# Self-attention value and output projections moved from plain fp32 matmuls to three-term split f32r products, with the SBUF overlays and semaphores this needs

A Trainium2 kernel in raw Bass, reviewed for correctness before it was run.

## The reference

~~~python
import numpy as np
import jax
import jax.numpy as jnp
def _softmax(x, axis=-1):
    return jax.nn.softmax(x, axis=axis)
def _gelu(x):
    return jax.nn.gelu(x, approximate=True)
def _silu(x):
    return jax.nn.silu(x)
def _sigmoid(x):
    return jax.nn.sigmoid(x)
def _layernorm(x, axis=-1, eps=1e-05):
    m = jnp.mean(x, axis=axis, keepdims=True)
    v = jnp.var(x, axis=axis, keepdims=True)
    return (x - m) / jnp.sqrt(v + eps)
def _scatter_add(tgt, idx, src, axis=0):
    return tgt.at[idx].add(src)
def _segment_sum(src, seg, n):
    return jax.ops.segment_sum(src, seg, n)
kernel_name = 'mk_perceiver_d1_seqx_r2_258c3a'
def setup_inputs(seed: int=0):
    np.random.seed(seed)
    _w = jnp.asarray
    def _rec_inputs():
        import jax
        import jax.numpy as jnp
        _rk = jax.random.key(seed)
        x = 7.22e-05 + 1 * jax.random.normal(jax.random.fold_in(_rk, 1), (16, 64, 512), jnp.float32)
        _lenS = 64 - jax.random.randint(jax.random.fold_in(_rk, 7), (16,), 0, max(1, 64 // 4) + 1, jnp.int32)
        _lenS2 = 1601 - jax.random.randint(jax.random.fold_in(_rk, 8), (16,), 0, max(1, 1601 // 4) + 1, jnp.int32)
        _ctx_1024P = jax.random.normal(jax.random.fold_in(_rk, 11), (16, 16, 512), jnp.float32)
        _ctx_1024c = jax.random.dirichlet(jax.random.fold_in(_rk, 511), 0.3 * jnp.ones((16,), jnp.float32), (16, 1601))
        _ctx_1024t = jnp.einsum('bsk,bkd->bsd', _ctx_1024c, _ctx_1024P)
        _ctx_1024t = _ctx_1024t * jax.lax.rsqrt(jnp.mean(jnp.square(_ctx_1024t)) + 1e-12) * 0.953939
        ctx_1024 = 4.13588e-05 + 0.999923 * (_ctx_1024t + 0.3 * jax.random.normal(jax.random.fold_in(_rk, 611), (16, 1601, 512), jnp.float32))
        _validS = jnp.arange(64)[None, :] < _lenS[:, None]
        _validS2 = jnp.arange(1601)[None, :] < _lenS2[:, None]
        _causal = jnp.tril(jnp.ones((64, 64), dtype=bool))
        mask_BxSxS2_ik1 = jnp.where(jnp.broadcast_to(_validS2[:, None, :], (16, 64, 1601)), 1, 0).astype(jnp.int32)
        return (x, ctx_1024, mask_BxSxS2_ik1)
    x, ctx_1024, mask_BxSxS2_ik1 = _rec_inputs()
    def _L0_xattn_setup():
        import jax, jax.numpy as jnp
        import numpy as np
        NEG = -9000000000000000.0
        EPS = 1e-05
        key = jax.random.key(seed)
        k1, k2, k3, k4 = jax.random.split(key, 4)
        B, S, D = (4, 1024, 512)
        q = jax.random.normal(k1, (B, S, D), dtype=jnp.float32)
        k = jax.random.normal(k2, (B, S, D), dtype=jnp.float32)
        v = jax.random.normal(k3, (B, S, D), dtype=jnp.float32)
        mask = jax.random.randint(k4, (B, S, S), 0, 2, dtype=jnp.int32)
        gamma = jnp.ones((D,), dtype=jnp.float32)
        beta = jnp.zeros((D,), dtype=jnp.float32)
        return {'q': q, 'k': k, 'v': v, 'mask': mask, 'gamma': gamma, 'beta': beta}
    _L0_xattn_all = _L0_xattn_setup()
    _L0_xattn_in = {k: v for k, v in _L0_xattn_all.items() if k in ('gamma', 'beta')}
    del _L0_xattn_all
    def _L0_attn_setup():
        import jax, jax.numpy as jnp
        import numpy as np
        B, S, H = (8, 1024, 512)
        key = jax.random.key(seed)
        k1, k2, k3 = jax.random.split(key, 3)
        x = jax.random.normal(k1, (B, S, H), dtype=jnp.float32)
        W_qkv = jax.random.normal(k2, (3 * H, H), dtype=jnp.float32) / np.sqrt(H)
        W_out = jax.random.normal(k3, (H, H), dtype=jnp.float32) / np.sqrt(H)
        return {'x': x, 'W_qkv': W_qkv, 'W_out': W_out}
    _L0_attn_all = _L0_attn_setup()
    _L0_attn_in = {k: v for k, v in _L0_attn_all.items() if k in ('W_qkv', 'W_out')}
    del _L0_attn_all
    def _L0_ffn_setup():
        import jax, jax.numpy as jnp
        import numpy as np
        HIDDEN = 512
        NUM_EXPERTS = 8
        TOP_K = 2
        FFN = 2048
        BATCH, SEQ = (4, 1024)
        key = jax.random.key(seed)
        k_x, k_r, k_w1, k_w2 = jax.random.split(key, 4)
        x = jax.random.normal(k_x, (BATCH, SEQ, HIDDEN), dtype=jnp.float32)
        router_w = jax.random.normal(k_r, (NUM_EXPERTS, HIDDEN), dtype=jnp.float32) * (1.0 / np.sqrt(HIDDEN))
        lim = float(np.sqrt(6.0 / (FFN + HIDDEN)))
        expert_w1 = jax.random.uniform(k_w1, (NUM_EXPERTS, FFN, HIDDEN), dtype=jnp.float32, minval=-lim, maxval=lim)
        expert_w2 = jax.random.uniform(k_w2, (NUM_EXPERTS, HIDDEN, FFN), dtype=jnp.float32, minval=-lim, maxval=lim)
        return {'x': x, 'router_w': router_w, 'expert_w1': expert_w1, 'expert_w2': expert_w2}
    _L0_ffn_all = _L0_ffn_setup()
    _L0_ffn_in = {k: v for k, v in _L0_ffn_all.items() if k in ('router_w', 'expert_w1', 'expert_w2')}
    del _L0_ffn_all
    return {'x': x, 'ctx_1024': ctx_1024, 'mask_BxSxS2_ik1': mask_BxSxS2_ik1, 'L0_xattn_gamma': _L0_xattn_in['gamma'], 'L0_xattn_beta': _L0_xattn_in['beta'], 'L0_attn_W_qkv': _L0_attn_in['W_qkv'], 'L0_attn_W_out': _L0_attn_in['W_out'], 'L0_ffn_router_w': _L0_ffn_in['router_w'], 'L0_ffn_expert_w1': _L0_ffn_in['expert_w1'], 'L0_ffn_expert_w2': _L0_ffn_in['expert_w2']}
def reference(x, ctx_1024, mask_BxSxS2_ik1, L0_xattn_gamma, L0_xattn_beta, L0_attn_W_qkv, L0_attn_W_out, L0_ffn_router_w, L0_ffn_expert_w1, L0_ffn_expert_w2):
    import jax
    import jax.numpy as jnp
    def _L0_xattn_ref(q, k, v, mask, gamma, beta):
        import jax, jax.numpy as jnp
        import numpy as np
        NEG = -9000000000000000.0
        EPS = 1e-05
        d_k = q.shape[-1]
        logits = jnp.einsum('bsd,btd->bst', q, k) / jnp.sqrt(jnp.asarray(d_k, q.dtype))
        logits = jnp.where(mask == 0, jnp.asarray(NEG, logits.dtype), logits)
        attn = jax.nn.softmax(logits, axis=-1)
        x = jnp.einsum('bst,btd->bsd', attn, v)
        mu = jnp.mean(x, axis=-1, keepdims=True)
        var = jnp.mean(jnp.square(x - mu), axis=-1, keepdims=True)
        xhat = (x - mu) * jax.lax.rsqrt(var + EPS)
        return xhat * gamma + beta
    def _L0_attn_ref(x, W_qkv, W_out):
        import jax, jax.numpy as jnp
        import numpy as np
        B, S, H = (8, 1024, 512)
        h = x.shape[-1]
        scale = 1.0 / np.sqrt(h).astype(np.float32)
        y = jnp.einsum('bsh,oh->bso', x, W_qkv).reshape(*x.shape, 3)
        q, k, v = (y[..., 0], y[..., 1], y[..., 2])
        scores = jnp.einsum('bqh,bkh->bqk', q, k) * scale
        attn = jax.nn.softmax(scores, axis=-1)
        ctx = jnp.einsum('bqk,bkh->bqh', attn, v)
        out = jnp.einsum('bsh,oh->bso', ctx, W_out)
        return out
    def _L0_ffn_ref(x, router_w, expert_w1, expert_w2):
        import jax, jax.numpy as jnp
        import numpy as np
        HIDDEN = 512
        NUM_EXPERTS = 8
        TOP_K = 2
        FFN = 2048
        BATCH, SEQ = (4, 1024)
        B, S, D = x.shape
        xf = x.reshape(-1, D)
        scores = xf @ router_w.T
        top_v, top_i = jax.lax.top_k(scores, TOP_K)
        routing_w = jax.nn.softmax(top_v, axis=-1)
        out = jnp.zeros_like(xf)
        for e in range(NUM_EXPERTS):
            w_e = jnp.sum(jnp.where(top_i == e, routing_w, 0.0), axis=-1)
            h = jax.nn.gelu(xf @ expert_w1[e].T, approximate=False)
            out = out + h @ expert_w2[e].T * w_e[:, None]
        return out.reshape(B, S, D)
    x = x + _L0_xattn_ref(_layernorm(x, axis=-1), ctx_1024, ctx_1024, mask_BxSxS2_ik1, L0_xattn_gamma, L0_xattn_beta)
    x = x + _L0_attn_ref(_layernorm(x, axis=-1), L0_attn_W_qkv, L0_attn_W_out)
    x = x + _L0_ffn_ref(_layernorm(x, axis=-1), L0_ffn_router_w, L0_ffn_expert_w1, L0_ffn_expert_w2)
    return x
_drawn_inputs = setup_inputs
def setup_inputs(seed=0):
    import zlib
    import numpy as np
    out = dict(_drawn_inputs(seed))
    spreads = {'L0_xattn_gamma': (1.0, 0.2), 'L0_xattn_beta': (0.0, 0.1)}
    factors = {}
    for name, (base, spread) in spreads.items():
        noise = np.random.default_rng([zlib.crc32(name.encode()), seed]).standard_normal(out[name].shape)
        drawn = base * np.exp(spread * noise) if base else spread * noise
        out[name] = jnp.asarray(drawn.astype(out[name].dtype))
    for name, factor in factors.items():
        out[name] = (out[name] * factor).astype(out[name].dtype)
    return out
~~~

## The kernel before

This version passed the check below.

Parts that the change does not touch are left out, as marked.

~~~python
from contextlib import ExitStack
import concourse.bass as bass
from concourse import mybir
ALU = mybir.AluOpType
ACT = mybir.ActivationFunctionType
AX = mybir.AxisListType
F32 = mybir.dt.float32
F32R = mybir.dt.float32r
I32 = mybir.dt.int32
P = 128
BATCH, SEQ, D = 16, 64, 512
T = 1601
TILES = BATCH * SEQ // P
KC = D // P
BLK = 512
CHUNKS = -(-T // P)
T_REST = T - (CHUNKS - 1) * P
NBLK = -(-T // BLK)
EXPERTS, FFN = 8, 2048
FB = FFN // BLK
FC = FFN // P
WB, WBLK = 2 * FB, KC * BLK
TOP_K = 2
TOKENS = TILES * P
SLOTS = (TOP_K * TOKENS + EXPERTS * (P - 1)) // P
ROOM = TOKENS // P
PLACES = EXPERTS * ROOM + 1
SCALE = float(D) ** -0.5
EPS = 1e-5
MASKED = -9000000000000000.0
LIMIT = 2.0 ** 53
HUGE = 3.0e38
GUESS = float(0x5F3759DF)
NEWTON = 3
C_ID, C_TRI, C_ONE, C_ME, C_SPARE, C_EXP = 0, P, 2 * P, 3 * P, 3 * P + 1, 3 * P + 2
C_ROOM = C_EXP + EXPERTS
C_SLOT = C_ROOM + EXPERTS
C_END = C_SLOT + SLOTS * EXPERTS
LOADED_TURNED = 1
SUM_ORDER = [NBLK - 1] + list(range(LOADED_TURNED, NBLK - 1)) + list(range(LOADED_TURNED))
TURN_ORDER = [NBLK - 1] + list(range(LOADED_TURNED, NBLK - 1))
FILLS_BLK = {b: 2 * KC if b < NBLK - 1 else 2 for b in TURN_ORDER}
FIRST_FILL = {b: 1 + sum(FILLS_BLK[c] for c in TURN_ORDER[:n]) for n, b in enumerate(TURN_ORDER)}
QK_FILLS = 1 + sum(FILLS_BLK.values())
P_FILLS = -(-CHUNKS // 4)
FILLS = QK_FILLS + P_FILLS
BANKS = 3
# ... lines 48 to 70 left out
class Steps:
    def __init__(self, engine, semaphore):
        self.engine, self.semaphore, self.before, self.n = engine, semaphore, 0, 0
    def then_next(self, instruction):
        instruction.then_inc(self.semaphore, 1)
        self.n += 1
        self.engine.wait_ge(self.semaphore, self.before + self.n)
    def enter(self, turn, per_turn):
        self.start = self.before + self.n
        self.before, self.n, self.per_turn = turn * per_turn + self.start, 0, per_turn
# ... lines 81 to 83 left out
def build(nc, x, ctx_in, ctx_turned, mask, gamma, beta, w_qkv, w_out, w_router, w1, w2, consts, acc):
    tokens_x = nc.dram_tensor("tokens_x", (TOKENS + P, D), F32, kind="Internal").ap()
    slots_m = nc.dram_tensor("slots_m", (PLACES * P, 2), F32, kind="Internal").ap()
    with ExitStack() as stack:
        def sb(name, shape, dt=F32):
            return stack.enter_context(nc.sbuf_tensor(name, shape, dt))
        def sem(name):
            return stack.enter_context(nc.semaphore(name))
        res = sb("res", [P, TILES * D])
        cst = sb("cst", [P, C_END])
        small = sb("small", [P, 64])
        route = sb("route", [P, 1100])
        zeros = sb("zeros", [P, D])
        nobody = sb("nobody", [P, PLACES, 2])
        with nc.sbuf_tensor("arena", [P, 44358 + 2 * KC * T_REST], F32) as arena:
            pass
        with nc.sbuf_tensor("before_w", [P, 13312], F32), nc.sbuf_tensor("w_raw_space", [P, WB, WBLK], F32) as w_raw_space:
            pass
        low_space = sb("low_space", [P, 12288], F32R)
        rows_space = sb("rows_space", [P, 2 * D])
        w_low = sb("w_low", [P, WB, WBLK], F32R)
        h_parts = sb("h_parts", [P, 2, FC, P], F32R)
        hid = sb("hid", [P, FFN])
        yb_space = sb("yb_space", [P, 2 * D])
        sb("gap", [P, 384])
        mid_space = sb("mid_space", [P, 6144], F32R)
        def view(at, *dims):
            n = 1
            for d in dims:
# ... lines 113 to 126 left out
        slot_no = cst[:, C_SLOT:C_END].rearrange("p (s e) -> p s e", e=EXPERTS)
        ctxb = [view(i * 2 * CHUNKS * D, 2, CHUNKS, D) for i in range(2)]
        ctxT = [view(26624 + i * 4096, 2, KC, BLK) for i in range(2)]
        ctxT_rest = view(44358, 2, KC, T_REST)
        mask_sb = arena[:, 34816:34816 + T].bitcast(I32)
        bound = arena[:, 36418:36418 + T]
        prob = arena[:, 38020:38020 + T]
        probT = view(39622, CHUNKS, P)
        xqT = [view(41286 + i * D, KC, P) for i in range(2)]
        xq = arena[:, 42310:42310 + D]
        att = arena[:, 42822:42822 + D]
        gam = arena[:, 43334:43334 + D]
        bet = arena[:, 43846:43846 + D]
        wqkv_sb = view(0, 3, KC, D)
        wo_sb = view(6144, KC, D)
        rw_sb = view(12288, KC, EXPERTS)
        SELF = 29696
        xn = [arena[:, SELF + i * D:SELF + (i + 1) * D] for i in range(2)]
        xnT = [view(SELF + (2 + i) * D, KC, P) for i in range(2)]
        qT = [view(SELF + (4 + i) * D, KC, P) for i in range(2)]
        kT = [view(SELF + (6 + i) * D, KC, P) for i in range(2)]
        vv = [arena[:, SELF + (8 + i) * D:SELF + (9 + i) * D] for i in range(2)]
        xr = [arena[:, SELF + (10 + i) * D:SELF + (11 + i) * D] for i in range(2)]
        cT = view(SELF + 12 * D, KC, P)
        xrT = view(SELF + 13 * D, KC, P)
        pr = [arena[:, SELF + 14 * D + i * P:SELF + 14 * D + (i + 1) * P] for i in range(2)]
        prT = arena[:, SELF + 14 * D + 2 * P:SELF + 14 * D + 3 * P]
        xg = [rows_space[:, i * D:(i + 1) * D] for i in range(2)]
        yb = [yb_space[:, i * D:(i + 1) * D] for i in range(2)]
        def flat(tensor, at_):
            return tensor[:, at_:at_ + WBLK]
        w_raw = [w_raw_space[:, b, :] for b in range(WB)]
        w_high = ([flat(low_space, 8192 + b * WBLK) for b in range(2)] + [flat(mid_space, b * WBLK) for b in range(3)]
                  + [flat(low_space, b * WBLK) for b in range(3)])
        xT_parts = [[low_space[:, 6144 + (2 * i + part) * D:6144 + (2 * i + part + 1) * D]
                     .rearrange("p (k t) -> p k t", k=KC) for part in range(2)] for i in range(2)]
        stats, mv, rstd = small[:, 0:6], small[:, 6:8], small[:, 8:9]
        var, half = small[:, 9:10], small[:, 18:19]
# ... lines 165 to 189 left out
        ps = stack.enter_context(nc.psum_tensor("ps", [P, 8 * BLK], F32))
        def bank(i, n=1):
            return ps[:, i * BLK:(i + n) * BLK]
        x_in, x1_in, x_rest_in, cst_in, gb_in = sem("x_in"), sem("x1_in"), sem("x_rest_in"), sem("cst_in"), sem("gb_in")
        ctx_here = [[sem(f"ctx_here{i}_{b}") for b in range(NBLK)] for i in range(2)]
# ... lines 195 to 198 left out
        filled = sem("filled")
        copied = {True: sem("copied_by_act"), False: sem("copied_by_dve")}
        scored = sem("scored")
        bound_ready = sem("bound_ready")
        masked = sem("masked")
        negtop_ready = sem("negtop_ready")
        exp_done = sem("exp_done")
        pv_block = sem("pv_block")
        att_read = sem("att_read")
        att_ready = sem("att_ready")
        res1 = sem("res1")
        w_in, zero_set, zero_out = sem("w_in"), sem("zero_set"), sem("zero_out")
        pr_clear = sem("pr_clear")
        xn_ready = sem("xn_ready")
        t1_done, t1_copied = sem("t1_done"), sem("t1_copied")
        q_done, q_copied = sem("q_done"), sem("q_copied")
        k_done, k_copied = sem("k_done"), sem("k_copied")
        v_done, v_copied = sem("v_done"), sem("v_copied")
        s_done, top_ready, e_done, pr_ready = sem("s_done"), sem("top_ready"), sem("e_done"), sem("pr_ready")
        pt_done, pt_copied = sem("pt_done"), sem("pt_copied")
        ct_done, ct_copied = sem("ct_done"), sem("ct_copied")
        o_done, res2 = sem("o_done"), sem("res2")
        xn2_ready = sem("xn2_ready")
        t2_done, t2_copied = sem("t2_done"), sem("t2_copied")
# ... lines 223 to 278 left out
        def _(sp):
# ... lines 280 to 321 left out
            sp.dma_start(res[:, 2 * D:].rearrange("p (t d) -> p t d", d=D),
                         x[2 * P:, :].rearrange("(t p) d -> p t d", p=P)).then_inc(x_rest_in, 16)
            load_ctx(1, 1, [0])
            with sp.Fori(1, TILES // 2) as h:
                for par in range(2):
                    p = h * 2 + par
                    load_turned(p, 0)
                    load_ctx(p, par)
            sp.wait_ge(pv_block, NBLK * (TILES - 1))
            sp.dma_start(wqkv_sb, w_qkv.rearrange("p (j k h) -> p j k h", j=3, k=KC)).then_inc(w_in, 16)
            sp.dma_start(wo_sb, w_out.rearrange("p (k h) -> p k h", k=KC)).then_inc(w_in, 16)
            sp.dma_start(rw_sb, w_router.rearrange("p (k e) -> p k e", k=KC)).then_inc(w_in, 16)
            sp.wait_ge(zero_set, 2)
            sp.dma_start(slots_m.rearrange("(s p) d -> p s d", p=P), nobody[:]).then_inc(zero_out, 16)
            sp.dma_start(tokens_x[TOKENS:TOKENS + P, :], zeros[:]).then_inc(zero_out, 16)
            sp.dma_start(acc[TOKENS:TOKENS + P, :], zeros[:]).then_inc(acc_set, 16)
            sp.wait_ge(pv_block, NBLK * TILES)
            for b in range(WB):
                load_block(sp, 0, b)
            with sp.Fori(0, TILES // 2) as h:
                for par in range(2):
                    t = h * 2 + par
# ... lines 344 to 351 left out
        def _(pool):
# ... lines 353 to 394 left out
            def fetch(i, h, par):
# ... lines 396 to 401 left out
                pool.wait_ge(m_here[par], h * 16 + 16)
                carry_pool_waits(pool, rows, 27)
                pool.indirect_dma_start(
                    out=xg[par], out_offset=None, in_=tokens_x,
# ... lines 406 to 448 left out
        def _(pe):
# ... lines 450 to 508 left out
            def pv(j, h, par):
# ... lines 510 to 518 left out
                for n, blk in enumerate(SUM_ORDER):
# ... lines 520 to 524 left out
                    for c in chunks:
                        m = P if c < CHUNKS - 1 else T_REST
                        for b in range(2):
                            mm = pe.matmul(att_ps[64 * b:64 * b + 64, :], probT[0:m, c, 64 * b:64 * b + 64],
                                           ctxb[par][0:m, b, c, :], start=(n == 0 and c == chunks[0]),
                                           stop=(n == NBLK - 1 and c == chunks[-1]))
                    mm.then_inc(pv_block, 1)
            pe.wait_ge(cst_in, 16)
            qk(0, 0, 0, -1)
            qk(1, 0, 1, 0)
            pv(0, 0, 0)
            with pe.Fori(0, TILES // 2 - 1) as h:
                for par in range(2):
                    j = h * 2 + (1 + par)
                    qk(j + 1, h + 1, par, j)
                    pv(j, h + par, 1 - par)
            pv(TILES - 1, TILES // 2 - 1, 1)
            S, TB, QB, KB, VB, MB, CB, OB = (bank(n) for n in range(8))
            def turn_first(j, par):
                pe.wait_ge(xn_ready, j + 1)
                for k in range(KC):
                    mm = pe.transpose(TB[:, k * P:(k + 1) * P], xn[par][:, k * P:(k + 1) * P], ident)
                mm.then_inc(t1_done, 1)
            def project(j, par, which, dst, copied_out, done, hcs=range(KC)):
                if 0 in hcs:
                    pe.wait_ge(t1_copied, j + 1)
                    if not isinstance(j, int) or j >= 1:
                        pe.wait_ge(copied_out, j)
                for hc in hcs:
                    for k in range(KC):
                        mm = pe.matmul(dst[:, hc * P:(hc + 1) * P], wqkv_sb[:, which, k, hc * P:(hc + 1) * P],
                                       xnT[par][:, k, :], start=(k == 0), stop=(k == KC - 1))
                if KC - 1 in hcs:
                    mm.then_inc(done, 1)
            def values(j, par):
                if not isinstance(j, int) or j >= 1:
                    pe.wait_ge(v_copied, j)
                for k in range(KC):
                    mm = pe.matmul(VB, xnT[par][:, k, :], wqkv_sb[:, 2, k, :], start=(k == 0), stop=(k == KC - 1))
                mm.then_inc(v_done, 1)
            def own_scores(j, par):
                pe.wait_ge(q_copied, j + 1)
                pe.wait_ge(k_copied, j + 1)
                if not isinstance(j, int) or j >= 1:
                    pe.wait_ge(e_done, j)
                if not isinstance(j, int):
                    pe.wait_ge(picked, j - 1)
                elif j >= 3:
# ... lines 573 to 579 left out
            def weigh(j, par):
                pe.wait_ge(pt_copied, j + 1)
                pe.wait_ge(v_copied, j + 1)
                if not isinstance(j, int) or j >= 1:
                    pe.wait_ge(ct_copied, j)
                for hc in range(KC):
                    mm = pe.matmul(CB[:, hc * P:(hc + 1) * P], vv[par][:, hc * P:(hc + 1) * P], prT,
                                   start=True, stop=True)
                mm.then_inc(ct_done, 1)
            def project_out(j):
                pe.wait_ge(ct_copied, j + 1)
                if not isinstance(j, int) or j >= 1:
                    pe.wait_ge(res2, j)
                for hc in range(KC):
                    mm = pe.matmul(OB, cT[:, hc, :], wo_sb[:, hc, :], start=(hc == 0), stop=(hc == KC - 1))
                mm.then_inc(o_done, 1)
            def turn_second(j, par, first):
                pe.wait_ge(xn2_ready, j + 1)
                pe.wait_ge(t1_copied, first)
                for k in range(KC):
                    mm = pe.transpose(TB[:, k * P:(k + 1) * P], xr[par][:, k * P:(k + 1) * P], ident)
                mm.then_inc(t2_done, 1)
            def router(j):
                pe.wait_ge(t2_copied, j + 1)
# ... lines 604 to 607 left out
            def ranks(j, par):
                pe.wait_ge(picked, j + 1)
                pe.matmul(S[:, P:P + EXPERTS], before_me, both[par], start=True, stop=False)
                pe.matmul(S[:, P:P + EXPERTS], ones, cum[par], start=False, stop=True).then_inc(rank_done, 1)
            def tile_step(j, par, front, back, back2, late=False):
                if front:
                    turn_first(j + 1, 1 - par)
# ... lines 615 to 618 left out
                if back:
                    turn_second(j - 1, 1 - par, j + 2 if front else TILES)
                turn_probs(j, par)
                if front:
# ... lines 623 to 625 left out
                    ranks(j - 2, par)
                if back:
                    router(j - 1)
                if late:
                    project_out(j)
                if front:
                    values(j + 1, 1 - par)
                if not late:
                    project_out(j)
            pe.wait_ge(w_in, 48)
            turn_first(0, 0)
            project(0, 0, 0, QB, q_copied, q_done)
            project(0, 0, 1, KB, k_copied, k_done)
            values(0, 0)
            pe.wait_ge(att_read, TILES)
            tile_step(0, 0, True, False, False)
            tile_step(1, 1, True, True, False)
            with pe.Fori(1, TILES // 2 - 1) as h:
                for par in range(2):
                    tile_step(h * 2 + par, par, True, True, True)
            tile_step(TILES - 2, 0, True, True, True, late=True)
            tile_step(TILES - 1, 1, False, True, True)
            pe.wait_ge(pos_ready, TILES - 2)
            ranks(TILES - 2, 0)
# ... lines 650 to 652 left out
            ranks(TILES - 1, 1)
            pe.matmul(bank(6)[:, 0:EXPERTS], ones, cum[TILES % 2], start=True, stop=True).then_inc(count_done, 1)
            UB, HB, YB, XB = [bank(0), bank(1), bank(2)], [bank(3), bank(4)], [bank(5), bank(6)], bank(7)
            def turn_x(i, h, par):
                pe.wait_ge(x_here[par], h * 16 + 16)
                if not isinstance(i, int) or i >= 1:
                    pe.wait_ge(x_ready, i)
                for k in range(KC):
                    mm = pe.transpose(XB[:, k * P:(k + 1) * P], xg[par][:, k * P:(k + 1) * P], ident)
                mm.then_inc(x_turned, 1)
            def product(out, rows, b, k, start, stop):
                high, low = w_high[b][:, k * BLK:(k + 1) * BLK], w_low[:, b, k * BLK:(k + 1) * BLK]
                pe.matmul(out, rows[0], high, start=start, stop=False)
                pe.matmul(out, rows[0], low, start=False, stop=False)
                return pe.matmul(out, rows[1], high, start=False, stop=stop)
            def up(i, e, par, f):
                pe.wait_ge(w_ready, e * WB + (f + 1))
                if not (isinstance(i, int) and i == 0 and f < 3):
                    pe.wait_ge(gelu_done, i * FB + (f - 2))
                for k in range(KC):
                    mm = product(UB[f % 3], [part[:, k, :] for part in xT_parts[par]], f, k, k == 0, k == KC - 1)
                mm.then_inc(up_done, 1)
            def turn_h(i, f):
                pe.wait_ge(gelu_done, i * FB + (f + 1))
                if not (isinstance(i, int) and i == 0 and f < 2):
                    pe.wait_ge(h_ready, i * FB + (f - 1))
                for c in range(4):
                    mm = pe.transpose(HB[f % 2][:, c * P:(c + 1) * P], hid[:, f * BLK + c * P:f * BLK + (c + 1) * P], ident)
                mm.then_inc(h_turned, 1)
            def down(i, e, par, f):
                pe.wait_ge(h_ready, i * FB + (f + 1))
                pe.wait_ge(w_ready, e * WB + (FB + f + 1))
                for c in range(4):
                    mm = product(YB[par], [h_parts[:, part, 4 * f + c, :] for part in range(2)], FB + f, c,
                                 f == 0 and c == 0, f == FB - 1 and c == 3)
                mm.then_inc(down_done, 1)
            def slot(i, h, par, last=False):
                e = 0 if isinstance(i, int) and i == 0 else pe.value_load(
                    slot_e[0:1, bass.ds(i, 1)], min_val=0, max_val=EXPERTS - 1)
                pe.wait_ge(x_ready, i + 1)
                up(i, e, par, 0)
                up(i, e, par, 1)
                turn_h(i, 0)
# ... lines 696 to 698 left out
                turn_h(i, 2)
                if not isinstance(i, int) or i >= 2:
                    pe.wait_ge(y_ready, i - 1)
                down(i, e, par, 0)
# ... lines 703 to 719 left out
        def _(act):
# ... lines 721 to 739 left out
            p_copies(0)
            with act.Fori(0, TILES // 2 - 1) as h:
                for par in range(2):
                    j = h * 2 + (1 + par)
                    exps(j, 1 - par)
                    qk_copies(j, j + 1, par)
                    p_copies(j)
            exps(TILES - 1, 1)
            p_copies(TILES - 1)
            def copy_t1(j, par):
                act.wait_ge(t1_done, j + 1)
                if not isinstance(j, int) or j >= 2:
                    act.wait_ge(v_done, j - 1)
                act.copy(xnT[par], bank(1).rearrange("p (k t) -> p k t", k=KC)).then_inc(t1_copied, 1)
            def copy_qkv(j, par):
                for n, (done, copied_out, dst) in enumerate(((q_done, q_copied, qT), (k_done, k_copied, kT),
                                                             (v_done, v_copied, vv))):
                    act.wait_ge(done, j + 1)
                    if not isinstance(j, int) or j >= 2:
                        act.wait_ge(s_done if n < 2 else ct_done, j - 1)
                    src = bank(2 + n)
                    if n < 2:
                        src = src.rearrange("p (k t) -> p k t", k=KC)
                    act.copy(dst[par], src).then_inc(copied_out, 1)
            def own_exps(j, par):
                act.wait_ge(top_ready, j + 1)
                for b in range(2):
                    q = slice(64 * b, 64 * b + 64)
                    e = nc.scalar.activation(pr[par][q, 64 * b:64 * b + 64], bank(0)[q, 64 * b:64 * b + 64], ACT.Exp,
                                             bias=negtop[q, par:par + 1], scale=SCALE,
                                             accum_out=rowsum[q, par:par + 1])
                e.then_inc(e_done, 1)
            def gate_exp(j, par):
                act.wait_ge(picked, j + 1)
                nc.scalar.activation(ratio[par], ratio[par], ACT.Exp).then_inc(ratio_ready, 1)
            copy_t1(0, 0)
            copy_qkv(0, 0)
            act.wait_ge(pr_clear, 2)
            copy_t1(1, 1)
            own_exps(0, 0)
            copy_qkv(1, 1)
            copy_t1(2, 0)
            own_exps(1, 1)
            copy_qkv(2, 0)
            with act.Fori(1, TILES // 2 - 1) as h:
                for par in range(2):
                    j = h * 2 + par
# ... lines 787 to 797 left out
            def split_high(e, b):
                act.wait_ge(raw_here[b], e * 16 + 16)
                act.copy(w_high[b], w_raw[b]).then_inc(w_high_ready, 1)
            def expert(i):
                return act.value_load(slot_e[0:1, bass.ds(i, 1)], min_val=0, max_val=EXPERTS - 1)
            def gelu(i, f):
                act.wait_ge(up_done, i * FB + (f + 1))
                if not (isinstance(i, int) and i == 0):
                    act.wait_ge(h_turned, i * FB + (f - FB + 1))
                nc.scalar.activation(hid[:, f * BLK:(f + 1) * BLK], bank(f % 3), ACT.Gelu).then_inc(gelu_done, 1)
            def high_h(i, f):
                act.wait_ge(h_turned, i * FB + (f + 1))
                if not (isinstance(i, int) and i == 0):
                    act.wait_ge(down_done, i * FB + (f - FB + 1))
                act.copy(h_parts[:, 0, 4 * f:4 * f + 4, :], bank(3 + f % 2).rearrange("p (c t) -> p c t", c=4)
                         ).then_inc(h_high_ready, 1)
            def high_x(i, par):
                act.wait_ge(x_turned, i + 1)
                act.copy(xT_parts[par][0], bank(7).rearrange("p (k t) -> p k t", k=KC)).then_inc(x_high_ready, 1)
            def slot(i, par, last=False):
                static = isinstance(i, int)
                e = 0 if static and i == 0 else expert(i)
# ... lines 820 to 845 left out
                if not last:
                    with act.If(after > e):
                        load_block(act, after, 3)
                        split_high(after, 1)
                        act.wait_ge(down_done, i * FB + 1)
                        load_block(act, after, 4)
                high_h(i, 3)
                if not last:
                    high_x(i + 1, 1 - par)
                    with act.If(after > e):
                        for b in range(5, WB):
                            act.wait_ge(down_done, i * FB + (b - FB + 1))
                            load_block(act, after, b)
                            split_high(after, b - 3)
            for b in range(2):
                split_high(0, b)
            gate_exp(TILES - 2, 0)
            gate_exp(TILES - 1, 1)
            act.wait_ge(res1, TILES)
            for b in range(2, 5):
                split_high(0, b)
            nc.scalar.activation(small[:, 26:27], half, ACT.Gelu)
            act.wait_ge(o_done, TILES)
            high_x(0, 0)
            act.wait_ge(slot_ready, 1)
            slot(0, 0)
            slot(1, 1)
            with act.Fori(1, SLOTS // 2) as h:
                for par in range(2):
                    with act.If(in_use(act) > h * 2 + par):
                        slot(h * 2 + par, par)
            with act.If(in_use(act) > SLOTS - 1):
                slot(SLOTS - 1, 0, last=True)
        @block.vector
        def _(dve):
# ... lines 881 to 884 left out
            def rsqrt_step(v):
# ... lines 886 to 888 left out
                own.then_next(dve.tensor_tensor(rstd, rstd, half, ALU.mult))
            def moments(src):
                carry_waits(dve)
                own.then_next(dve.bn_stats(stats, src))
                carry_waits(dve)
                own.then_next(dve.bn_aggr(mv, stats))
            NORM = 2 + 2 + 3 * NEWTON
            def normalize(dst, src):
                moments(src)
                rsqrt_start(var, mv[:, 1:2])
# ... lines 899 to 901 left out
            def queries(p):
                if not isinstance(p, int) or p >= 1:
                    dve.wait_ge(filled, filled_at(p - 2 if not isinstance(p, int) or p > 1 else -1, 0))
                normalize(xq, tile_of(p)).then_inc(xq_ready, 1)
            def softmax(j, par):
# ... lines 907 to 916 left out
            def attended(j, par):
                dve.wait_ge(pv_block, j * NBLK + NBLK)
                own.then_next(dve.reciprocal(inv, rowsum[:, par:par + 1]))
                if not isinstance(j, int) or j >= 1:
                    dve.wait_ge(res1, j)
                dve.tensor_scalar(att, bank(7), inv, None, ALU.mult).then_inc(att_read, 1)
                dve.wait_ge(att_read, j + 1)
            def attended_norm(part):
                if part == 0:
                    moments(att)
# ... lines 927 to 930 left out
                if part == 2 + NEWTON:
                    dve.tensor_scalar(att, att, mv[:, 0:1], rstd, ALU.subtract, ALU.mult).then_inc(att_ready, 1)
            def copies(j, p, par, rs):
                for r in rs:
                    if not by_act(r):
                        dve.wait_ge(filled, filled_at(j, r))
                        place(dve, j, p, par, r).then_inc(copied[False], 1)
            dve.wait_ge(x_in, 16)
            queries(0)
# ... lines 940 to 975 left out
            def tops(j, par):
                dve.wait_ge(s_done, j + 1)
                for b in range(2):
                    q = slice(64 * b, 64 * b + 64)
                    own.then_next(dve.tensor_reduce(top[q, :], bank(0)[q, 64 * b:64 * b + 64], AX.X, ALU.max))
                dve.tensor_scalar(negtop[:, par:par + 1], top, -SCALE, None, ALU.mult).then_inc(top_ready, 1)
            def probs(j, par):
# ... lines 983 to 985 left out
            def copy_pt(j):
                dve.wait_ge(pt_done, j + 1)
                if not isinstance(j, int) or j >= 1:
                    dve.wait_ge(ct_done, j)
                dve.tensor_copy(prT, bank(5)[:, 0:P]).then_inc(pt_copied, 1)
            def copy_ct(j):
                dve.wait_ge(ct_done, j + 1)
                if not isinstance(j, int) or j >= 1:
                    dve.wait_ge(o_done, j)
                dve.tensor_copy(cT, bank(6).rearrange("p (k t) -> p k t", k=KC)).then_inc(ct_copied, 1)
            def copy_t2(j):
                dve.wait_ge(t2_done, j + 1)
                if not isinstance(j, int) or j >= 1:
                    dve.wait_ge(r_done, j)
                dve.tensor_copy(xrT, bank(1).rearrange("p (k t) -> p k t", k=KC)).then_inc(t2_copied, 1)
            def route_first(j, par):
                dve.wait_ge(r_done, j + 1)
                own.then_next(dve.tensor_copy(logit, bank(5)[:, P:P + EXPERTS]))
                src = logit
                for n in range(TOP_K):
                    own.then_next(dve.tensor_reduce(best[:, n:n + 1], src, AX.X, ALU.max))
                    own.then_next(dve.tensor_scalar(tmp, src, best[:, n:n + 1], -100.0, ALU.is_equal, ALU.mult))
                    own.then_next(dve.tensor_tensor(tmp, tmp, expert_no, ALU.add))
                    own.then_next(dve.tensor_reduce(low, tmp, AX.X, ALU.min))
                    own.then_next(dve.tensor_scalar(pick[par][n], tmp, low, None, ALU.is_equal))
                    if n == 0:
                        own.then_next(dve.scalar_tensor_tensor(out=logit2, in0=pick[par][0], scalar=-HUGE, in1=logit,
# ... lines 1013 to 1017 left out
            FIRST_STEPS = 1 + 5 * TOP_K + 1 + 2
            def route_second(j, par):
# ... lines 1020 to 1027 left out
                dve.wait_ge(ratio_ready, j + 1)
                own.then_next(dve.tensor_scalar(low, ratio[par], 1.0, None, ALU.add))
                own.then_next(dve.reciprocal(meta[par][:, 0, 0:1], low))
                own.then_next(dve.tensor_tensor(meta[par][:, 1, 0:1], ratio[par], meta[par][:, 0, 0:1], ALU.mult))
                dve.tensor_scalar(token, token, float(P), None, ALU.add).then_inc(pos_ready, 1)
                dve.wait_ge(pos_ready, j + 1)
            SECOND_STEPS = 1 + 4 * TOP_K + 3
            def second_norm(j, h, par):
                dve.wait_ge(o_done, j + 1)
                dve.tensor_tensor(tile_of(j), bank(7), tile_of(j), ALU.add).then_inc(res2, 1)
                dve.wait_ge(res2, j + 1)
                if not isinstance(j, int) or j >= 2:
                    dve.wait_ge(x_out[par], h * 16)
                normalize(xr[par], tile_of(j)).then_inc(xn2_ready, 1)
            def tile_step(j, h, par, front, back, back2, late=False):
                tops(j, par)
                probs(j, par)
                if back:
                    copy_t2(j - 1)
                copy_pt(j)
                if front:
                    first_norm(j + 2, par)
                copy_ct(j)
                if back2:
                    route_second(j - 2, par)
                if late:
                    second_norm(j, h, par)
                if back:
                    route_first(j - 1, 1 - par)
                if not late:
                    second_norm(j, h, par)
            own.then_next(dve.memset(cum[0], 0.0))
            own.then_next(dve.tensor_copy(token, me))
            first_norm(0, 0)
            first_norm(1, 1)
            attended(TILES - 1, 1)
            for part in range(3 + NEWTON):
                attended_norm(part)
            tile_step(0, 0, 0, True, False, False)
            tile_step(1, 0, 1, True, True, False)
            with dve.Fori(1, TILES // 2 - 1) as h:
                own.enter(h - 1, 2 * (2 + 1 + 2 * NORM + FIRST_STEPS + SECOND_STEPS))
                for par in range(2):
                    tile_step(h * 2 + par, h, par, True, True, True)
                own.leave(TILES // 2 - 2)
            for j in range(TILES - 2, TILES):
                tile_step(j, j // 2, j % 2, False, True, True, late=(j == TILES - 2))
            copy_t2(TILES - 1)
            route_second(TILES - 2, 0)
            route_first(TILES - 1, 1)
            def split_low(e, b):
                dve.wait_ge(w_high_ready, e * WB + (b + 1))
                dve.tensor_tensor(w_low[:, b, :], w_raw[b], w_high[b].bitcast(F32), ALU.subtract).then_inc(w_ready, 1)
            def low_x(i, par):
                dve.wait_ge(x_high_ready, i + 1)
                dve.tensor_tensor(xT_parts[par][1], bank(7).rearrange("p (k t) -> p k t", k=KC),
                                  xT_parts[par][0].bitcast(F32), ALU.subtract).then_inc(x_ready, 1)
            route_second(TILES - 1, 1)
            split_low(0, 0)
# ... lines 1087 to 1107 left out
            def low_h(i, f):
                dve.wait_ge(h_high_ready, i * FB + (f + 1))
                chunks = slice(4 * f, 4 * f + 4)
                dve.tensor_tensor(h_parts[:, 1, chunks, :], bank(3 + f % 2).rearrange("p (c t) -> p c t", c=4),
                                  h_parts[:, 0, chunks, :].bitcast(F32), ALU.subtract).then_inc(h_ready, 1)
            def copy_y(i, h, par):
                dve.wait_ge(down_done, i * FB + FB)
                if not isinstance(i, int) or i >= 2:
                    dve.wait_ge(added[par], h * 16)
                dve.wait_ge(gate_ready, i + 1)
                dve.tensor_scalar(yb[par], bank(5 + par), gm[par][:, 0:1], None, ALU.mult).then_inc(y_ready, 1)
            def expert(i):
                return dve.value_load(slot_e[0:1, bass.ds(i, 1)], min_val=0, max_val=EXPERTS - 1)
            def slot(i, h, par, last=False):
                static = isinstance(i, int)
                e = 0 if static and i == 0 else expert(i)
# ... lines 1124 to 1160 left out
def kernel(x, ctx_1024, mask_BxSxS2_ik1, L0_xattn_gamma, L0_xattn_beta, L0_attn_W_qkv, L0_attn_W_out,
# ... lines 1162 to 1192 left out
    args = [nc.dram_tensor(k, v.shape, mybir.dt.from_np(v.dtype), kind="ExternalInput").ap() for k, v in a.items()]
    out = nc.dram_tensor("out_0", (TOKENS + P, D), F32, kind="ExternalOutput").ap()
# ... lines 1195 to 1198 left out
~~~

## The change

The value projection and the output projection of the self-attention stage stop using fp32 matmuls and use the high/low f32r split that the expert layers already use: `rows_high*high + rows_high*low + rows_low*high`. The two weight blocks are loaded raw, rounded to a high part by ScalarE, and reduced to a low part in place by VectorE. The normalized activations and the attention context get the same split in `xn_parts` and `c_parts`. The new buffers lie over arena space that is idle in this phase, and ScalarE's first expert-weight rounding now waits until the last output projection has finished.

~~~diff
--- before.py
+++ after.py
@@ -96,8 +96,19 @@
         zeros = sb("zeros", [P, D])
         nobody = sb("nobody", [P, PLACES, 2])
         with nc.sbuf_tensor("arena", [P, 44358 + 2 * KC * T_REST], F32) as arena:
             pass
+        with ExitStack() as given_back:
+            def lay(name, shape, dt):
+                return given_back.enter_context(nc.sbuf_tensor(name, shape, dt))
+            lay("before_vo", [P, 4096], F32)
+            with nc.sbuf_tensor("vo_raw", [P, 2, WBLK], F32) as vo_raw:
+                pass
+            vo_low = lay("vo_low", [P, 2, WBLK], F32R)
+            vo_high = lay("vo_high", [P, 2, WBLK], F32R)
+            lay("before_parts", [P, 37248 - 12288], F32)
+            xn_parts = lay("xn_parts", [P, 2, 2, KC, P], F32R)
+            c_parts = lay("c_parts", [P, 2, KC, P], F32R)
         with nc.sbuf_tensor("before_w", [P, 13312], F32), nc.sbuf_tensor("w_raw_space", [P, WB, WBLK], F32) as w_raw_space:
             pass
         low_space = sb("low_space", [P, 12288], F32R)
         rows_space = sb("rows_space", [P, 2 * D])
@@ -136,19 +147,17 @@
         xq = arena[:, 42310:42310 + D]
         att = arena[:, 42822:42822 + D]
         gam = arena[:, 43334:43334 + D]
         bet = arena[:, 43846:43846 + D]
-        wqkv_sb = view(0, 3, KC, D)
-        wo_sb = view(6144, KC, D)
+        wqk_sb = view(0, 2, KC, D)
         rw_sb = view(12288, KC, EXPERTS)
         SELF = 29696
         xn = [arena[:, SELF + i * D:SELF + (i + 1) * D] for i in range(2)]
         xnT = [view(SELF + (2 + i) * D, KC, P) for i in range(2)]
         qT = [view(SELF + (4 + i) * D, KC, P) for i in range(2)]
         kT = [view(SELF + (6 + i) * D, KC, P) for i in range(2)]
         vv = [arena[:, SELF + (8 + i) * D:SELF + (9 + i) * D] for i in range(2)]
         xr = [arena[:, SELF + (10 + i) * D:SELF + (11 + i) * D] for i in range(2)]
-        cT = view(SELF + 12 * D, KC, P)
         xrT = view(SELF + 13 * D, KC, P)
         pr = [arena[:, SELF + 14 * D + i * P:SELF + 14 * D + (i + 1) * P] for i in range(2)]
         prT = arena[:, SELF + 14 * D + 2 * P:SELF + 14 * D + 3 * P]
         xg = [rows_space[:, i * D:(i + 1) * D] for i in range(2)]
@@ -206,8 +215,11 @@
         pv_block = sem("pv_block")
         att_read = sem("att_read")
         att_ready = sem("att_ready")
         res1 = sem("res1")
+        vo_in = [sem(f"vo_in{i}") for i in range(2)]
+        vo_high_ready, vo_ready = sem("vo_high_ready"), sem("vo_ready")
+        xn_high_ready, xn_parts_ready = sem("xn_high_ready"), sem("xn_parts_ready")
         w_in, zero_set, zero_out = sem("w_in"), sem("zero_set"), sem("zero_out")
         pr_clear = sem("pr_clear")
         xn_ready = sem("xn_ready")
         t1_done, t1_copied = sem("t1_done"), sem("t1_copied")
@@ -327,10 +339,11 @@
                     p = h * 2 + par
                     load_turned(p, 0)
                     load_ctx(p, par)
             sp.wait_ge(pv_block, NBLK * (TILES - 1))
-            sp.dma_start(wqkv_sb, w_qkv.rearrange("p (j k h) -> p j k h", j=3, k=KC)).then_inc(w_in, 16)
-            sp.dma_start(wo_sb, w_out.rearrange("p (k h) -> p k h", k=KC)).then_inc(w_in, 16)
+            sp.dma_start(wqk_sb, w_qkv[:, 0:2 * WBLK].rearrange("p (j k h) -> p j k h", j=2, k=KC)).then_inc(w_in, 16)
+            sp.dma_start(vo_raw[:, 0, :], w_qkv[:, 2 * WBLK:]).then_inc(vo_in[0], 16)
+            sp.dma_start(vo_raw[:, 1, :], w_out).then_inc(vo_in[1], 16)
             sp.dma_start(rw_sb, w_router.rearrange("p (k e) -> p k e", k=KC)).then_inc(w_in, 16)
             sp.wait_ge(zero_set, 2)
             sp.dma_start(slots_m.rearrange("(s p) d -> p s d", p=P), nobody[:]).then_inc(zero_out, 16)
             sp.dma_start(tokens_x[TOKENS:TOKENS + P, :], zeros[:]).then_inc(zero_out, 16)
@@ -539,8 +552,13 @@
                     qk(j + 1, h + 1, par, j)
                     pv(j, h + par, 1 - par)
             pv(TILES - 1, TILES // 2 - 1, 1)
             S, TB, QB, KB, VB, MB, CB, OB = (bank(n) for n in range(8))
+            def product(out, rows, high, low, k, start, stop):
+                high, low = high[:, k * BLK:(k + 1) * BLK], low[:, k * BLK:(k + 1) * BLK]
+                pe.matmul(out, rows[0], high, start=start, stop=False)
+                pe.matmul(out, rows[0], low, start=False, stop=False)
+                return pe.matmul(out, rows[1], high, start=False, stop=stop)
             def turn_first(j, par):
                 pe.wait_ge(xn_ready, j + 1)
                 for k in range(KC):
                     mm = pe.transpose(TB[:, k * P:(k + 1) * P], xn[par][:, k * P:(k + 1) * P], ident)
@@ -551,17 +569,21 @@
                     if not isinstance(j, int) or j >= 1:
                         pe.wait_ge(copied_out, j)
                 for hc in hcs:
                     for k in range(KC):
-                        mm = pe.matmul(dst[:, hc * P:(hc + 1) * P], wqkv_sb[:, which, k, hc * P:(hc + 1) * P],
+                        mm = pe.matmul(dst[:, hc * P:(hc + 1) * P], wqk_sb[:, which, k, hc * P:(hc + 1) * P],
                                        xnT[par][:, k, :], start=(k == 0), stop=(k == KC - 1))
                 if KC - 1 in hcs:
                     mm.then_inc(done, 1)
             def values(j, par):
                 if not isinstance(j, int) or j >= 1:
                     pe.wait_ge(v_copied, j)
+                if isinstance(j, int) and j == 0:
+                    pe.wait_ge(vo_ready, 1)
+                pe.wait_ge(xn_parts_ready, j + 1)
                 for k in range(KC):
-                    mm = pe.matmul(VB, xnT[par][:, k, :], wqkv_sb[:, 2, k, :], start=(k == 0), stop=(k == KC - 1))
+                    mm = product(VB, [xn_parts[:, par, part, k, :] for part in range(2)], vo_high[:, 0, :],
+                                 vo_low[:, 0, :], k, k == 0, k == KC - 1)
                 mm.then_inc(v_done, 1)
             def own_scores(j, par):
                 pe.wait_ge(q_copied, j + 1)
                 pe.wait_ge(k_copied, j + 1)
@@ -589,10 +611,13 @@
             def project_out(j):
                 pe.wait_ge(ct_copied, j + 1)
                 if not isinstance(j, int) or j >= 1:
                     pe.wait_ge(res2, j)
+                else:
+                    pe.wait_ge(vo_ready, 2)
                 for hc in range(KC):
-                    mm = pe.matmul(OB, cT[:, hc, :], wo_sb[:, hc, :], start=(hc == 0), stop=(hc == KC - 1))
+                    mm = product(OB, [c_parts[:, part, hc, :] for part in range(2)], vo_high[:, 1, :], vo_low[:, 1, :],
+                                 hc, hc == 0, hc == KC - 1)
                 mm.then_inc(o_done, 1)
             def turn_second(j, par, first):
                 pe.wait_ge(xn2_ready, j + 1)
                 pe.wait_ge(t1_copied, first)
@@ -631,9 +656,9 @@
                 if front:
                     values(j + 1, 1 - par)
                 if not late:
                     project_out(j)
-            pe.wait_ge(w_in, 48)
+            pe.wait_ge(w_in, 32)
             turn_first(0, 0)
             project(0, 0, 0, QB, q_copied, q_done)
             project(0, 0, 1, KB, k_copied, k_done)
             values(0, 0)
@@ -659,19 +684,15 @@
                     pe.wait_ge(x_ready, i)
                 for k in range(KC):
                     mm = pe.transpose(XB[:, k * P:(k + 1) * P], xg[par][:, k * P:(k + 1) * P], ident)
                 mm.then_inc(x_turned, 1)
-            def product(out, rows, b, k, start, stop):
-                high, low = w_high[b][:, k * BLK:(k + 1) * BLK], w_low[:, b, k * BLK:(k + 1) * BLK]
-                pe.matmul(out, rows[0], high, start=start, stop=False)
-                pe.matmul(out, rows[0], low, start=False, stop=False)
-                return pe.matmul(out, rows[1], high, start=False, stop=stop)
             def up(i, e, par, f):
                 pe.wait_ge(w_ready, e * WB + (f + 1))
                 if not (isinstance(i, int) and i == 0 and f < 3):
                     pe.wait_ge(gelu_done, i * FB + (f - 2))
                 for k in range(KC):
-                    mm = product(UB[f % 3], [part[:, k, :] for part in xT_parts[par]], f, k, k == 0, k == KC - 1)
+                    mm = product(UB[f % 3], [part[:, k, :] for part in xT_parts[par]], w_high[f],
+                                 w_low[:, f, :], k, k == 0, k == KC - 1)
                 mm.then_inc(up_done, 1)
             def turn_h(i, f):
                 pe.wait_ge(gelu_done, i * FB + (f + 1))
                 if not (isinstance(i, int) and i == 0 and f < 2):
@@ -682,9 +703,10 @@
             def down(i, e, par, f):
                 pe.wait_ge(h_ready, i * FB + (f + 1))
                 pe.wait_ge(w_ready, e * WB + (FB + f + 1))
                 for c in range(4):
-                    mm = product(YB[par], [h_parts[:, part, 4 * f + c, :] for part in range(2)], FB + f, c,
+                    mm = product(YB[par], [h_parts[:, part, 4 * f + c, :] for part in range(2)], w_high[FB + f],
+                                 w_low[:, FB + f, :], c,
                                  f == 0 and c == 0, f == FB - 1 and c == 3)
                 mm.then_inc(down_done, 1)
             def slot(i, h, par, last=False):
                 e = 0 if isinstance(i, int) and i == 0 else pe.value_load(
@@ -750,8 +772,10 @@
                 act.wait_ge(t1_done, j + 1)
                 if not isinstance(j, int) or j >= 2:
                     act.wait_ge(v_done, j - 1)
                 act.copy(xnT[par], bank(1).rearrange("p (k t) -> p k t", k=KC)).then_inc(t1_copied, 1)
+                act.wait_ge(t1_copied, j + 1)
+                act.copy(xn_parts[:, par, 0, :, :], xnT[par]).then_inc(xn_high_ready, 1)
             def copy_qkv(j, par):
                 for n, (done, copied_out, dst) in enumerate(((q_done, q_copied, qT), (k_done, k_copied, kT),
                                                              (v_done, v_copied, vv))):
                     act.wait_ge(done, j + 1)
@@ -772,8 +796,11 @@
             def gate_exp(j, par):
                 act.wait_ge(picked, j + 1)
                 nc.scalar.activation(ratio[par], ratio[par], ACT.Exp).then_inc(ratio_ready, 1)
             copy_t1(0, 0)
+            for n in range(2):
+                act.wait_ge(vo_in[n], 16)
+                act.copy(vo_high[:, n, :], vo_raw[:, n, :]).then_inc(vo_high_ready, 1)
             copy_qkv(0, 0)
             act.wait_ge(pr_clear, 2)
             copy_t1(1, 1)
             own_exps(0, 0)
@@ -856,17 +883,17 @@
                         for b in range(5, WB):
                             act.wait_ge(down_done, i * FB + (b - FB + 1))
                             load_block(act, after, b)
                             split_high(after, b - 3)
+            act.wait_ge(o_done, TILES)
             for b in range(2):
                 split_high(0, b)
             gate_exp(TILES - 2, 0)
             gate_exp(TILES - 1, 1)
             act.wait_ge(res1, TILES)
             for b in range(2, 5):
                 split_high(0, b)
             nc.scalar.activation(small[:, 26:27], half, ACT.Gelu)
-            act.wait_ge(o_done, TILES)
             high_x(0, 0)
             act.wait_ge(slot_ready, 1)
             slot(0, 0)
             slot(1, 1)
@@ -991,9 +1018,12 @@
             def copy_ct(j):
                 dve.wait_ge(ct_done, j + 1)
                 if not isinstance(j, int) or j >= 1:
                     dve.wait_ge(o_done, j)
-                dve.tensor_copy(cT, bank(6).rearrange("p (k t) -> p k t", k=KC)).then_inc(ct_copied, 1)
+                src = bank(6).rearrange("p (k t) -> p k t", k=KC)
+                own.then_next(dve.tensor_copy(c_parts[:, 0, :, :], src))
+                dve.tensor_tensor(c_parts[:, 1, :, :], src, c_parts[:, 0, :, :].bitcast(F32), ALU.subtract
+                                  ).then_inc(ct_copied, 1)
             def copy_t2(j):
                 dve.wait_ge(t2_done, j + 1)
                 if not isinstance(j, int) or j >= 1:
                     dve.wait_ge(r_done, j)
@@ -1038,8 +1068,16 @@
                 dve.wait_ge(res2, j + 1)
                 if not isinstance(j, int) or j >= 2:
                     dve.wait_ge(x_out[par], h * 16)
                 normalize(xr[par], tile_of(j)).then_inc(xn2_ready, 1)
+            def low_xn(j, par):
+                dve.wait_ge(xn_high_ready, j + 1)
+                dve.tensor_tensor(xn_parts[:, par, 1, :, :], xnT[par], xn_parts[:, par, 0, :, :].bitcast(F32),
+                                  ALU.subtract).then_inc(xn_parts_ready, 1)
+            def low_vo(n):
+                dve.wait_ge(vo_high_ready, n + 1)
+                dve.tensor_tensor(vo_low[:, n, :], vo_raw[:, n, :], vo_high[:, n, :].bitcast(F32), ALU.subtract
+                                  ).then_inc(vo_ready, 1)
             def tile_step(j, h, par, front, back, back2, late=False):
                 tops(j, par)
                 probs(j, par)
                 if back:
@@ -1047,8 +1085,10 @@
                 copy_pt(j)
                 if front:
                     first_norm(j + 2, par)
                 copy_ct(j)
+                if not isinstance(j, int) or j + 1 < TILES:
+                    low_xn(j + 1, 1 - par)
                 if back2:
                     route_second(j - 2, par)
                 if late:
                     second_norm(j, h, par)
@@ -1059,15 +1099,18 @@
             own.then_next(dve.memset(cum[0], 0.0))
             own.then_next(dve.tensor_copy(token, me))
             first_norm(0, 0)
             first_norm(1, 1)
+            low_xn(0, 0)
+            low_vo(0)
             attended(TILES - 1, 1)
             for part in range(3 + NEWTON):
                 attended_norm(part)
+            low_vo(1)
             tile_step(0, 0, 0, True, False, False)
             tile_step(1, 0, 1, True, True, False)
             with dve.Fori(1, TILES // 2 - 1) as h:
-                own.enter(h - 1, 2 * (2 + 1 + 2 * NORM + FIRST_STEPS + SECOND_STEPS))
+                own.enter(h - 1, 2 * (2 + 1 + 1 + 2 * NORM + FIRST_STEPS + SECOND_STEPS))
                 for par in range(2):
                     tile_step(h * 2 + par, h, par, True, True, True)
                 own.leave(TILES // 2 - 2)
             for j in range(TILES - 2, TILES):
~~~

## The check

The check is the build for the chip, then a run in the instruction-level simulator with its race detector on. The run must end, and the outputs must be finite and agree with the reference within bounds. The ways it can end:

A. it passes
B. a data race: two accesses to the same memory (SBUF, PSUM or DRAM) that nothing orders, a PSUM bank conflict among them
C. a semaphore race: a wait that different increments can meet, or an increment or clear that is not ordered with a wait and can change what the wait sees
D. deadlock or hang: instructions wait on each other for ever, whether the build finds the cycle, the simulator stops, or the run times out
E. NaN or inf turns up in an output or on the way
F. wrong values: finite, but they differ from the reference by more than the check allows
G. a read of memory that was never written or still holds another tile's data, or an access out of bounds
H. the build refuses the kernel: no space, an operand or instruction that the hardware rules do not allow, or a check of the builder such as low-precision accumulation
I. the chip stops the program with an error

## The review, before the run

**Overlays (words from the arena base).**
- `wqk_sb` is 0–4096, `vo_raw` and `vo_low` are 4096–8192, `vo_high` is 8192–12288, and `rw_sb` starts at 12288.
- `xn_parts` is 37248–39296, right after `prT` ends at 37248. `c_parts` is 39296–40320.
- The nested allocations are released in LIFO order and all sizes are multiples of 64 bytes. `vo_raw` and `vo_low` therefore coincide exactly, as `w_raw_space` and `w_low` already do.

**Old owners of these bytes.**
- 0–12288 lies in `ctxb[0]`, last read by pv(6). The loads follow `sp.wait_ge(pv_block, NBLK * (TILES - 1))`, and ACT writes `vo_high` only after `vo_in`.
- `xn_parts` covers the tail of `bound` and the head of `prob`. Its first write follows `t1_done`, which PE raises after pv(7). ACT has also passed the last `exps`, which should come after DVE's last use of `bound`; that code is not shown.
- `c_parts` covers `prob` and `probT`. Its first write follows `ct_done`, also after pv(7).

**New owners.**
- `w_high[0..1]` is 8192–12288, over `vo_high`. `xT_parts` is 6144–8192, over `vo_low`. `w_high[2]` and `w_high[3]` lie over `xn_parts` and `c_parts`.
- ACT is the first writer of each `w_high` block and of the high halves of `xT_parts`; VectorE writes the low halves, after `x_high_ready`. `act.wait_ge(o_done, TILES)` now precedes `split_high(0, 0)`, so all of them follow the last PE read.
- DVE's reads of `vo_high`, `xn_parts` and `c_parts` reach `o_done` through `vo_ready`, `xn_parts_ready` and `ct_copied`.

**Reuse per tile.**
- `copy_t1(j)` waits `v_done >= j-1`, so values(j-2) has finished. That PE step waited for `xn_parts_ready`, so DVE's reads of `xnT[par]` and of the high part are also covered.
- q and k projections read `xnT` before `values` in PE order, so `v_done` still bounds them.
- ACT's second copy waits on `t1_copied` before it reads `xnT`.
- `c_parts` has one buffer; `copy_ct(j)` waits `o_done >= j`. Bank 6 is freed by `ct_copied`, now raised by the second DVE read.

**Counts.**
- `w_in` has two DMAs, 32, and PE waits 32.
- `low_xn` runs once before the tiles and for j = 0..6, giving 8; `values` runs 8 times.
- `vo_ready` reaches 2; `values(0)` waits 1 and `project_out(0)` waits 2.
- `copy_ct` adds one `own` step per tile, and `own.enter` has the extra `+ 1` inside the factor 2.

**Deadlock.**
- values(j+1) now needs `low_xn(j+1)`, which follows `copy_ct(j)` on DVE and so needs weigh(j). The old `copy_ct`/`project_out` order places weigh(j) earlier in the PE step.
- `low_xn` precedes `route_second`, so a `gate_exp` behind ACT's value copy closes no cycle.
- For the `late` tile, PE runs project_out(6) before values(7), and DVE offers copy_ct(6) and then low_xn(7).
- ACT's moved wait needs project_out(7), which needs copy_ct(7) and second_norm(6). Neither needs gate_exp(6) or gate_exp(7). gate_exp(5) and earlier lie before the move.
- `low_xn(0)` ahead of `attended(7)` needs pv(7), the `w_in` loads, turn_first(0) and ACT's copy, none of which waits for that `attended`.

**Layout, dtype, numerics.**
- `w_qkv[:, 0:2*WBLK]` is q and k, and the remainder is v; WBLK = 2048 = KC·D. Both old call sites of the changed `product`, in `up` and `down`, pass the new arguments.
- Both operands of every split matmul are F32R. Each VectorE subtraction has at most one PSUM input, which respects the limit in the Trainium skill's PSUM page.
- The dropped low·low term is tiny. It now precedes the router, so a near-tied top-2 choice could flip, which is unlikely over 1024 tokens.

The place that deserves the least trust is the arena reuse at 37248–40320, because the code that reads `bound` and `prob` is partly out of sight. Next is `dve.tensor_copy` rounding PSUM data to F32R, where the older high parts came from ScalarE.

A 86%, B 4%, C 1%, D 3%, E 0.5%, F 2.5%, G 0.5%, H 2%, I 0.5%.
Forecast: A.

## The result

The version passed the check.

## An earlier try

An earlier version of this change deadlocked:

~~~text
DeadlockException: Deadlock detected!
simulate(): machine quiescent with 20 timeline(s) still parked — deadlock:
  core 0 I-1840: parked on SemWait { wait: SyncWait { sync_type: semaphore, id: 137, ant_name: Some("w_in"), wait_mode: sem_ge_imm, wait_value: Some(48), wait_reg: None }, receive_overhead_ns: 12 }
  core 0 I-3630: parked on SemWait { wait: SyncWait { sync_type: semaphore, id: 142, ant_name: Some("t1_done"), wait_mode: sem_ge_imm, wait_value: Some(1), wait_reg: None }, receive_overhead_ns: 8 }
  core 0 I-3632: parked on DeviceAcquire { device: Engine { engine: Activation, component: WAIT_STAGE }, role: OTHER, parts: DeviceParts { mask: 65535, mode: 0 } }
  core 0 I-3634: parked on DeviceAcquire { device: Engine { engine: Activation, component: WAIT_STAGE }, role: OTHER, parts: DeviceParts { mask: 65535, mode: 0 } }
  core 0 I-3636: parked on DeviceAcquire { device: Engine { engine: Activation, component: WAIT_STAGE }, role: OTHER, parts: DeviceParts { mask: 65535, mode: 0 } }
  core 0 I-3638: parked on DeviceAcquire { device: Engine { engine: Activation, component: WAIT_STAGE }, role: OTHER, parts: DeviceParts { mask: 65535, mode: 0 } }
[cut]
~~~

From that version to this one:

~~~diff
--- before.py
+++ after.py
@@ -651,19 +651,19 @@
                     ranks(j - 2, par)
                 if back:
                     router(j - 1)
                 if late:
                     project_out(j)
                 if front:
                     values(j + 1, 1 - par)
                 if not late:
                     project_out(j)
-            pe.wait_ge(w_in, 48)
+            pe.wait_ge(w_in, 32)
             turn_first(0, 0)
             project(0, 0, 0, QB, q_copied, q_done)
             project(0, 0, 1, KB, k_copied, k_done)
             values(0, 0)
             pe.wait_ge(att_read, TILES)
             tile_step(0, 0, True, False, False)
             tile_step(1, 1, True, True, False)
             with pe.Fori(1, TILES // 2 - 1) as h:
                 for par in range(2):
~~~

## Why

**The `w_in` count, decided by the runs.** The change splits the old weight loads. The q and k block (`wqk_sb`) and the router weights (`rw_sb`) still raise `w_in`. The v and output blocks raise `vo_in[0]` and `vo_in[1]`. That leaves two DMAs at 16 each on `w_in`, 32 in all.

The earlier try kept `pe.wait_ge(w_in, 48)`, and the shown diff to this version is that single line. In code order, this wait stands before `turn_first(0, 0)` on PE, and the two loads stand on SP after `sp.wait_ge(pv_block, NBLK * (TILES - 1))`. PE waited for a third increment that nothing issues. The report shows a wait on `w_in` for 48. It also shows a wait on `t1_done` for 1, which fits ACT's `copy_t1(0, 0)`, whose increment comes from `turn_first(0, 0)` behind PE's wait. With 32 the kernel passes.

**Weight split in place.** `vo_low` lies on the bytes of `vo_raw`. ACT reads the raw block into `vo_high` and raises `vo_high_ready`. VectorE overwrites only after `dve.wait_ge(vo_high_ready, n + 1)`. PE reads after `vo_ready` reaches 1 for `values(0)` and 2 for `project_out(0)`. Each load has its own semaphore. With one shared semaphore, a wait for 16 could be met by increments of both loads (the Trainium skill's "DMA: Bandwidth & Descriptors"). Not run.

**Reuse by the expert phase.** `vo_high` is words 8192 to 12288, which become `w_high[0]` and `w_high[1]`. `split_high` itself waits only for `raw_here`. The moved `act.wait_ge(o_done, TILES)` therefore holds ACT back until the last output projection has read `vo_high`. At the old place of that wait, `split_high(0, 1)` could overwrite the high half of the output weights while `project_out` still read it. Not run.

**Activation split.** `copy_t1` waits for its own `t1_copied` before it reads `xnT` for the high part. `low_xn` waits for `xn_high_ready`, and `values` waits for `xn_parts_ready`. Reuse of a parity is held by `act.wait_ge(v_done, j - 1)`. Calls match: one `low_xn(0, 0)` and seven from `tile_step`, against eight `values`.

**Context split.** `copy_ct` now has two VectorE steps. The first goes through `own.then_next`, so the subtraction reads a finished high part. `ct_copied` is raised by the second, so PE refills bank 6 only after both reads. `c_parts` is single, and `dve.wait_ge(o_done, j)` protects it. `own.enter` gained `+ 1` inside the factor 2. Without it, by the printed `enter`, thresholds on the second trip of that loop would start two too low, and waits could pass early, unless `leave`, whose lines are left out, checks the count first. Not run.

**Order between engines.** `low_xn(j + 1)` follows `copy_ct(j)` on VectorE, so `values(j + 1)` needs `weigh(j)` first. At the end of PE's step, after the last lines left out, only `ranks`, `router`, `values` and `project_out` are printed, so the call to `weigh` stands in lines left out, ahead of them. The pass agrees.

**Numbers.** Each product keeps three of four terms and drops low times low.

The evidence does not settle how large the error margin is, whether each other guard is needed, or the order inside lines left out. No run removes any of those guards.

## On a chip

A simulator pass does not show that the chip rounds to float32r in `act.copy` and `dve.tensor_copy` as the simulator does, so the size of the low parts and the error margin stay open; nothing shown measures this. The timing gain of the split products is not shown either.

## The review in hindsight

The forecast was right. The step that carried most weight was the count "`w_in` has two DMAs, 32, and PE waits 32", since the earlier try failed on exactly that number. The check of the moved `o_done` wait against the bytes of `w_high[0..1]` was the other strong step, because it tied the reordered line to the new overlay.

Two places were thinner than they read. The exact overlay was argued from "all sizes are multiples of 64 bytes", but no page or line shown states that granule; the existing `w_raw_space` and `w_low` pair, which the review also names, was the better support. The claim that the old order places `weigh(j)` early enough gives only `weigh(j)` before `project_out(j)`. For most tiles `values(j + 1)` stands before `project_out(j)`, so the missing step was that the printed end of `tile_step` leaves no place for `weigh` between them. Neither changes the conclusion.

## What to carry to other kernels

When a load is moved from one semaphore to another, recount the increments left on the old one and check every wait on it against the new count; here 48 against 32 stopped the kernel. When an idle region gets a new tenant, find the next writer of those bytes in the following phase and check that its wait covers the new tenant's last read. Give loads that are in flight together and waited for separately a semaphore each.
